# A change to a kernel

A Trainium2 kernel in Tile. Each change is traced through the code before it is run; then its result is given, and at the end why.

## The kernel

This version passes the check below.

~~~python
import math
from contextlib import ExitStack
import concourse.bass as bass
import concourse.tile as tile
from concourse import mybir
from concourse.masks import make_identity, make_upper_triangular
from concourse._compat import with_exitstack
FP = mybir.dt.float32
AF = mybir.ActivationFunctionType
ALU = mybir.AluOpType
AX = mybir.AxisListType
P = 128
NH = 16
DH = 16
LN_EPS = 1e-5
DEN_EPS = 1e-6
def keep_written_order(tc):
    before = {}
    order = mybir.DependencyInfo(mybir.DependencyClass.NoSync, mybir.DependencyReason.DATA)
    for ins in list(tc.nc.cur_bb.bb.instructions):
        if ins.engine in before:
            tc.add_manual_dep(ins, before[ins.engine].name, order, reason="written order")
        before[ins.engine] = ins
@with_exitstack
def kernel_body(
    ctx: ExitStack,
    tc: tile.TileContext,
    x: bass.AP,
    w_attn: bass.AP,
    b_attn: bass.AP,
    w_proj: bass.AP,
    b_proj: bass.AP,
    omega: bass.AP,
    wgT: bass.AP,
    bg: bass.AP,
    wiT: bass.AP,
    woT: bass.AP,
    aT: bass.AP,
    bT: bass.AP,
    cT: bass.AP,
    wmod: bass.AP,
    out: bass.AP,
):
    nc = tc.nc
    B, T, C = x.shape
    KC = C // P
    M = omega.shape[1]
    E = wgT.shape[1]
    ER = aT.shape[1]
    R_ = ER // E
    F = wiT.shape[1]
    NF = F // P
    TB = 512
    NT = TB // P
    NBLK = T // TB
    NG = 4
    HG = NH // NG
    HW = 2 * DH
    CH = 8
    COPY2 = 64
    ONE = 2 * ER
    LR = COPY2 + ONE + ER + 2
    W0, RHO = ONE + ER, ONE + ER + 1
    assert M == P and KC == 2 and C == NH * DH and ONE == 32
    const = ctx.enter_context(tc.tile_pool(name="const", bufs=1))
    work = ctx.enter_context(tc.tile_pool(name="work", bufs=2))
    dram = ctx.enter_context(
        tc.tile_pool(name="dram", bufs=2, space=bass.MemoryType.DRAM)
    )
    psum = ctx.enter_context(tc.tile_pool(name="psum", bufs=5, space=bass.MemoryType.PSUM))
    def mm_tile(name):
        return psum.tile([P, TB], FP, tag="mm", name=name)
    N = B * NBLK
    st = {}
    def load(i, pieces=1):
        b, blk = divmod(i, NBLK)
        xt = work.tile([P, NT, C], FP, tag="xt", name=f"xt{i}", bufs=5)
        src = x[b, blk * TB : (blk + 1) * TB, :].rearrange("(t p) c -> p t c", p=P)
        n = NT // pieces
        for t in range(0, NT, n):
            nc.sync.dma_start(xt[:, t : t + n, :], src[:, t : t + n, :])
        st[i] = {"x": xt}
    w_sb = const.tile([P, KC, 3 * C], FP, name="w_sb")
    wi_sb = const.tile([P, KC, F], FP, name="wi_sb")
    wga_sb = const.tile([P, KC, E + ER], FP, name="wga_sb")
    bg_bc = const.tile([P, E], FP, name="bg_bc")
    bqk = const.tile([P, 4], FP, name="bqk")
    bv_bc = const.tile([P, C], FP, name="bv_bc")
    lb_sb = const.tile([LR, F], FP, name="lb_sb")
    om = const.tile([P, M], FP, name="om")
    wp_g = [const.tile([P, KC, C], FP, name=f"wp_g{b}") for b in range(B)]
    wo_g = [const.tile([P, NF, C], FP, name=f"wo_g{b}") for b in range(B)]
    bp_g = [const.tile([P, C], FP, name=f"bp_g{b}") for b in range(B)]
    modT = const.tile([P, 12, B], FP, name="modT")
    scale1 = const.tile([P, 2, KC, B], FP, name="scale1")
    ct_sb = const.tile([P, KC, B], FP, name="ct_sb")
    nc.sync.dma_start(ct_sb, cT.rearrange("(k p) b -> p k b", p=P))
    load(0, NT)
    wm = []
    for n in range(6):
        wm.append(work.tile([P, KC, C], FP, tag="g", name=f"wm{n}", bufs=NF))
    wmv = wmod.rearrange("(k p) n -> p k n", p=P)
    wav = w_attn.rearrange("(k p) n -> p k n", p=P)
    for n in (0, 1):
        nc.scalar.dma_start(wm[n], wmv[:, :, n * C : (n + 1) * C])
    nc.vector.memset(om, -0.5)
    cs = const.tile([P, KC, B], FP, name="cs")
    sig = const.tile([P, KC, B], FP, name="sig")
    nc.scalar.activation(sig, ct_sb, AF.Exp, scale=-1.0)
    nc.vector.tensor_scalar_add(sig, sig, 1.0)
    nc.vector.reciprocal(sig, sig)
    nc.vector.tensor_mul(cs, ct_sb, sig)
    csb = []
    for b in range(B):
        csb.append(work.tile([P, KC, P], FP, tag="r", name=f"csb{b}"))
        nc.vector.tensor_copy(csb[b], cs[:, :, b : b + 1].to_broadcast([P, KC, P]))
    nc.scalar.dma_start(bqk, b_attn[0 : 2 * C].rearrange("(c p) -> p c", p=P))
    for n in (0, 1):
        nc.scalar.dma_start(w_sb[:, :, n * C : (n + 1) * C], wav[:, :, n * C : (n + 1) * C])
    for j in range(HG):
        nc.sync.dma_start(om[2 * DH * j : 2 * DH * j + DH, :], omega)
    nc.sync.dma_start(w_sb[:, :, 2 * C : 3 * C], wav[:, :, 2 * C : 3 * C])
    nc.sync.dma_start(bv_bc, b_attn[2 * C : 3 * C].partition_broadcast(P))
    load(1)
    ident = const.tile([P, P], FP, name="ident")
    make_identity(nc, ident)
    lnm = const.tile([P, 1], FP, name="lnm")
    nc.vector.memset(lnm, -0.5 * math.log(M))
    mhalf = const.tile([P, NT], FP, name="mhalf")
    nc.vector.memset(mhalf, -0.5)
    causal = const.tile([P, P], FP, name="causal")
    make_upper_triangular(nc, causal, val=1.0, diag=True)
    spread = const.tile([LR, P], FP, name="spread")
    for r0, w in ((0, W0), (COPY2, COPY2 + RHO)):
        nc.vector.tensor_copy(
            spread[r0 : r0 + W0 + 2, :],
            ident[r0 : r0 + W0 + 2, w : w + 1].to_broadcast([W0 + 2, P]),
        )
    tie = const.tile([P, E, E], FP, name="tie")
    nc.vector.memset(tie, 0.0)
    for e in range(1, E):
        nc.vector.memset(tie[:, e, 0:e], 1.0)
    def load_more(s):
        if s == 0:
            for n in (3, 4, 2, 5):
                nc.sync.dma_start(wm[n], wmv[:, :, n * C : (n + 1) * C])
        elif s == 1:
            for b in range(B):
                nc.sync.dma_start(wp_g[b], w_proj.rearrange("(k p) n -> p k n", p=P))
                nc.sync.dma_start(bp_g[b], b_proj.partition_broadcast(P))
        elif s == 4:
            nc.sync.dma_start(wga_sb[:, :, 0:E], wgT.rearrange("(k p) n -> p k n", p=P))
            nc.sync.dma_start(wga_sb[:, :, E : E + ER], aT.rearrange("(k p) n -> p k n", p=P))
            nc.sync.dma_start(bg_bc, bg.partition_broadcast(P))
        elif s == 5:
            nc.sync.dma_start(wo_g[0], woT.rearrange("(k p) n -> p k n", p=P))
        elif s == 6:
            for r0 in (0, COPY2):
                for r1 in (0, ER, 2 * ER):
                    nc.sync.dma_start(lb_sb[r0 + r1 : r0 + r1 + ER, :], bT)
        elif s == 8:
            nc.sync.dma_start(wi_sb, wiT.rearrange("(k p) n -> p k n", p=P))
        elif s == 9:
            nc.sync.dma_start(wo_g[1], woT.rearrange("(k p) n -> p k n", p=P))
        elif s == 11:
            for r0 in (0, COPY2):
                nc.vector.tensor_scalar_mul(
                    lb_sb[r0 : r0 + ER, :], lb_sb[r0 : r0 + ER, :], -1.0
                )
    def columns(which):
        pm = mm_tile(f"pm{which}")
        pmv = pm[:, 0 : 4 * B].rearrange("p (n b) -> p n b", b=B)
        for n in range(4):
            for k in range(KC):
                nc.tensor.matmul(
                    pmv[:, n, :],
                    wm[3 * which + n // 2][:, k, (n % 2) * P : (n % 2 + 1) * P],
                    cs[:, k, :],
                    start=(k == 0),
                    stop=(k == KC - 1),
                )
        nc.vector.tensor_copy(modT[:, 6 * which : 6 * which + 4, :], pmv)
        nc.vector.tensor_scalar_add(
            scale1[:, which], modT[:, 6 * which + 2 : 6 * which + 4, :], 1.0
        )
    def gate(b, gi):
        pg = mm_tile(f"pg{b}_{gi}")
        for k in range(KC):
            nc.tensor.matmul(
                pg[:, 0:C], csb[b][:, k, :], wm[2 + 3 * gi][:, k, :],
                start=(k == 0), stop=(k == KC - 1),
            )
        gt2 = work.tile([P, 2, C], FP, tag="rho", name=f"gate{b}_{gi}", bufs=1)
        sgn, row = gt2[:, 0, :], gt2[:, 1, :]
        nc.vector.tensor_scalar(sgn, pg[:, 0:C], 0.0, 2.0, ALU.is_ge, ALU.mult)
        nc.vector.tensor_scalar_add(sgn, sgn, -1.0)
        nc.vector.tensor_mul(row, pg[:, 0:C], sgn)
        nc.vector.scalar_tensor_tensor(row, row, 0.25, sgn, ALU.max, ALU.mult)
        if gi == 0:
            nc.vector.tensor_mul(
                wp_g[b], wp_g[b], row.unsqueeze(1).to_broadcast([P, KC, C])
            )
            nc.vector.tensor_mul(bp_g[b], bp_g[b], row)
        else:
            for f in range(0, NF, 2):
                nc.vector.tensor_mul(
                    wo_g[b][:, f : f + 2, :], wo_g[b][:, f : f + 2, :],
                    row.unsqueeze(1).to_broadcast([P, 2, C]),
                )
    def ln_stats(src, nm):
        stats = work.tile([P, NT, 6], FP, tag="stats", name=f"stats{nm}")
        mv = work.tile([P, NT, 2], FP, tag="mv", name=f"mv{nm}")
        for t in range(NT):
            nc.vector.bn_stats(stats[:, t, :], src[:, t, :])
            nc.vector.bn_aggr(mv[:, t, :], stats[:, t, :])
        rstd = work.tile([P, NT], FP, tag="rstd", name=f"rstd{nm}")
        nc.vector.tensor_scalar_add(rstd, mv[:, :, 1], LN_EPS)
        nc.gpsimd.tensor_tensor(rstd, rstd, mhalf, ALU.pow)
        return mv, rstd
    def ln_apply(src, mv, rstd, nm):
        xh = work.tile([P, NT, C], FP, tag="xh", name=f"xh{nm}", bufs=1)
        for t in range(NT):
            nc.vector.tensor_scalar(
                xh[:, t, :], src[:, t, :], mv[:, t, 0:1], rstd[:, t : t + 1],
                ALU.subtract, ALU.mult,
            )
        return xh
    def to_channels(src, dst, b, which, nm):
        for k in range(KC):
            pt = mm_tile(f"pt{nm}_{k}")
            for t in range(NT):
                nc.tensor.transpose(
                    pt[:, t * P : (t + 1) * P], src[:, t, k * P : (k + 1) * P], ident
                )
            nc.vector.tensor_scalar(
                dst[:, k, :], pt,
                scale1[:, which, k, b : b + 1],
                modT[:, 6 * which + k, b : b + 1],
                ALU.mult, ALU.add,
            )
    def norm1_stats(i):
        st[i]["ln"] = ln_stats(st[i]["x"], f"a{i}")
    def norm1(i):
        s = st[i]
        s["xh"] = ln_apply(s["x"], *s["ln"], f"a{i}")
    def add_bias(i):
        s = st[i]
        nc.gpsimd.tensor_add(
            s["x"], s["x"], bp_g[i // NBLK][:].unsqueeze(1).to_broadcast([P, NT, C])
        )
    def channels1(i):
        s = st[i]
        s["hT"] = work.tile([P, KC, TB], FP, tag="hT", name=f"hT{i}", bufs=1)
        to_channels(s["xh"], s["hT"], i // NBLK, 0, f"a{i}")
        s["feat"], s["qd"] = {}, {}
    def query_key(i, n):
        s = st[i]
        pq = mm_tile(f"pq{i}_{n}")
        for k in range(KC):
            nc.tensor.matmul(
                pq, w_sb[:, k, n * P : (n + 1) * P], s["hT"][:, k, :],
                start=(k == 0), stop=(k == KC - 1),
            )
        qs = work.tile([P, 2, TB], FP, tag="qs", name=f"qs{i}_{n}")
        nc.vector.tensor_scalar(
            qs[:, 0, :], pq, bqk[:, n : n + 1], 1.0 / math.sqrt(DH), ALU.add, ALU.mult
        )
        nc.scalar.activation(qs[:, 1, :], qs[:, 0, :], AF.Square)
        qd = dram.tile([2 * HG, 2, DH, TB], FP, tag="qd", name=f"qd{i}_{n}", bufs=4)
        nc.sync.dma_start(qd[:, 0], qs[:, 0, :])
        if i == 0:
            nc.scalar.dma_start(qd[:, 1], qs[:, 1, :])
        else:
            nc.sync.dma_start(qd[:, 1], qs[:, 1, :])
        s["qd"][n] = qd
    def reload(i, n, hf):
        side, g = divmod(2 * n + hf, NG)
        f = work.tile([P, TB], FP, tag=f"f{side}{g}", name=f"f{i}_{side}{g}", bufs=1)
        nc.sync.dma_start(f, st[i]["qd"][n][hf * HG : (hf + 1) * HG].rearrange("j s d t -> (j s d) t"))
        st[i]["feat"][side, g] = f
    def values(i, t0, t1):
        s = st[i]
        if t0 == 0:
            s["v"] = work.tile([P, NT, NH, HW], FP, tag="v", name=f"v{i}")
            nc.gpsimd.memset(s["v"][:, :, :, DH:HW], 1.0)
        for t in range(t0, t1):
            pv = mm_tile(f"pv{i}_{t}")
            for k in range(KC):
                nc.tensor.matmul(
                    pv[:, 0:C], s["hT"][:, k, t * P : (t + 1) * P], w_sb[:, k, 2 * C : 3 * C],
                    start=(k == 0), stop=(k == KC - 1),
                )
            nc.vector.tensor_add(
                s["v"][:, t, :, 0:DH],
                pv[:, 0:C].rearrange("p (h d) -> p h d", d=DH),
                bv_bc[:].rearrange("p (h d) -> p h d", d=DH),
            )
    S, R, phi, staged, y = {}, {}, {}, {}, {}
    def features(i, g, side):
        f = st[i]["feat"][side, g]
        pps = []
        for j in range(HG):
            pp = mm_tile(f"pp{i}_{g}{j}{side}")
            rs = slice(2 * DH * j, 2 * DH * (j + 1))
            nc.tensor.matmul(
                pp, om[rs, :], f[rs, :], start=True, stop=True, tile_position=(2 * DH * j, 0)
            )
            pps.append(pp)
        return i, g, side, pps
    def exponentials(i, g, side, pps, j0, j1):
        for j in range(j0, j1):
            ph = work.tile(
                [P, TB], FP, tag=f"phi{side}", name=f"phi{i}_{g}{j}{side}", bufs=2 * HG
            )
            nc.scalar.activation(ph, pps[j], AF.Exp, bias=lnm)
            phi[i, g, side, j] = ph
    def carried(i, t):
        return (i % NBLK, t) != (NBLK - 1, NT - 1)
    def scores(i, g, t):
        ts = slice(t * P, (t + 1) * P)
        q, k = ([phi[i, g, side, j] for j in range(HG)] for side in range(2))
        pa = psum.tile([P, TB], FP, tag="at", name=f"pa{i}_{g}{t}", bufs=2)
        for j in range(HG):
            nc.tensor.matmul(
                pa[:, j * P : (j + 1) * P], k[j][:, ts], q[j][:, ts], start=True, stop=True
            )
        am = work.tile([P, HG, P], FP, tag="am", name=f"am{i}_{g}{t}")
        nc.vector.tensor_mul(
            am, pa[:].rearrange("p (h q) -> p h q", h=HG),
            causal[:].unsqueeze(1).to_broadcast([P, HG, P]),
        )
        kt = None
        if carried(i, t):
            pk = psum.tile([P, TB], FP, tag="at", name=f"pk{i}_{g}{t}", bufs=2)
            for j in range(HG):
                nc.tensor.transpose(pk[:, j * P : (j + 1) * P], k[j][:, ts], ident)
            kt = work.tile([P, HG, M], FP, tag="kt", name=f"kt{i}_{g}{t}")
            if t % 2 == 0:
                nc.scalar.copy(kt[:].rearrange("p h m -> p (h m)"), pk)
            else:
                nc.vector.tensor_copy(kt[:].rearrange("p h m -> p (h m)"), pk)
        staged[i, g, t] = (am, kt)
    def state_and_outputs(i, g, t):
        ts = slice(t * P, (t + 1) * P)
        am, kt = staged.pop((i, g, t))
        fresh = i % NBLK == 0 and t == 0
        bank = psum.tile([P, TB], FP, tag="s", name=f"ps{i}_{g}{t}", bufs=1)
        ps, py, pt = (bank[:, n * P : (n + 1) * P] for n in range(3))
        vs = [st[i]["v"][:, t, g * HG + j, :] for j in range(HG)]
        rows = [slice(j * HW, (j + 1) * HW) for j in range(HG)]
        if kt is not None:
            for j in range(HG):
                nc.tensor.matmul(ps[rows[j], :], vs[j], kt[:, j, :], start=True, stop=True)
        for j in range(HG):
            nc.tensor.matmul(py[rows[j], :], vs[j], am[:, j, :], start=True, stop=fresh)
        if not fresh:
            for j in range(HG):
                nc.tensor.matmul(
                    py[rows[j], :], S[g][:, rows[j]], phi[i, g, 0, j][:, ts],
                    start=False, stop=True,
                )
        if kt is not None:
            new = work.tile([P, M], FP, tag=f"R{g}", name=f"R{i}_{g}{t}")
            if fresh:
                nc.vector.tensor_copy(new, ps)
            else:
                nc.vector.tensor_add(new, ps, R[g])
            R[g] = new
        if t == 0:
            y[g] = work.tile([P, TB], FP, tag="y", name=f"y{i}_{g}")
        nc.vector.tensor_copy(y[g][:, ts], py)
        if t == NT - 1:
            if g == 0:
                st[i]["ydr"] = dram.tile([NG, HG, 2, DH, TB], FP, tag="ydr", name=f"ydr{i}")
            nc.sync.dma_start(st[i]["ydr"][g].rearrange("j s d t -> (j s d) t"), y[g])
        return pt
    def state(i, g, t, pt):
        if not carried(i, t):
            return
        nc.tensor.transpose(pt, R[g], ident)
        new = work.tile([P, P], FP, tag=f"S{g}", name=f"S{i}_{g}{t}")
        nc.scalar.copy(new, pt)
        S[g] = new
    def divide_load(i):
        s = st[i]
        den = work.tile([P, TB // CH], FP, tag="den", name=f"den{i}")
        nc.sync.dma_start(
            den, s["ydr"][:, :, 1, 0, :].rearrange("g j (c t) -> (g j) c t", c=CH)
        )
        num = work.tile([P, KC, TB], FP, tag="num", name=f"num{i}", bufs=1)
        for k in range(KC):
            nc.sync.dma_start(
                num[:, k, :],
                s["ydr"][2 * k : 2 * k + 2, :, 0].rearrange("g j d t -> (g j) d t"),
            )
        s["den"], s["yT"] = den, num
    def divide_invert(i):
        s = st[i]
        den = s["den"]
        nc.vector.tensor_scalar_add(den, den, DEN_EPS)
        nc.vector.reciprocal(den, den)
        rdr = dram.tile([NH, TB], FP, tag="rdr", name=f"rdr{i}")
        nc.sync.dma_start(rdr[:].rearrange("h (c t) -> (h c) t", c=CH), den)
        inv = work.tile([P, KC, TB], FP, tag="inv", name=f"inv{i}", bufs=1)
        for k in range(KC):
            nc.sync.dma_start(
                inv[:, k, :],
                rdr[k * 8 : (k + 1) * 8, :].unsqueeze(1).to_broadcast([8, DH, TB]),
            )
        s["inv"] = inv
    def divide(i):
        s = st[i]
        for k in range(KC):
            nc.vector.tensor_mul(s["yT"][:, k, :], s["yT"][:, k, :], s["inv"][:, k, :])
    def project(i, t0, t1):
        s = st[i]
        for t in range(t0, t1):
            po = mm_tile(f"po{i}_{t}")
            for k in range(KC):
                nc.tensor.matmul(
                    po[:, 0:C], s["yT"][:, k, t * P : (t + 1) * P], wp_g[i // NBLK][:, k, :],
                    start=(k == 0), stop=(k == KC - 1),
                )
            nc.vector.tensor_add(s["x"][:, t, :], po[:, 0:C], s["x"][:, t, :])
    def norm2_stats(i):
        st[i]["ln"] = ln_stats(st[i]["x"], f"f{i}")
    def norm2(i):
        st[i]["xh"] = ln_apply(st[i]["x"], *st[i]["ln"], f"f{i}")
    def channels2(i):
        h2 = work.tile([P, KC, TB], FP, tag="h2", name=f"h2_{i}", bufs=1)
        to_channels(st[i]["xh"], h2, i // NBLK, 1, f"f{i}")
        st[i]["h2"] = h2
    def router(i):
        s = st[i]
        pr = mm_tile(f"pr{i}")
        prv = pr[:, 0 : NT * (E + ER)].rearrange("p (t n) -> p t n", n=E + ER)
        for t in range(NT):
            for k in range(KC):
                nc.tensor.matmul(
                    prv[:, t, :], s["h2"][:, k, t * P : (t + 1) * P], wga_sb[:, k, :],
                    start=(k == 0), stop=(k == KC - 1),
                )
        lo = work.tile([P, NT, E, R_], FP, tag="lo", name=f"lo{i}")
        nc.vector.tensor_copy(
            lo[:].rearrange("p t e r -> p t (e r)"), prv[:, :, E : E + ER]
        )
        sc = work.tile([P, NT, E], FP, tag="sc", name=f"sc{i}")
        nc.vector.tensor_add(
            sc, prv[:, :, 0:E], bg_bc[:].unsqueeze(1).to_broadcast([P, NT, E])
        )
        red = work.tile([P, NT, 1], FP, tag="red", name=f"red{i}")
        nc.vector.tensor_reduce(red, sc, AX.X, ALU.max)
        nc.vector.tensor_tensor(sc, sc, red[:].to_broadcast([P, NT, E]), ALU.subtract)
        nc.scalar.activation(sc, sc, AF.Exp)
        s["lo"], s["sc"] = lo, sc
    def choose(i):
        s = st[i]
        lo, sc = s["lo"], s["sc"]
        los = work.tile([P, NT, LR], FP, tag="los", name=f"los{i}")
        nc.gpsimd.memset(los, 0.0)
        tot = work.tile([P, NT, 1], FP, tag="tot", name=f"tot{i}")
        nc.vector.tensor_reduce(tot, sc, AX.X, ALU.add)
        nc.vector.reciprocal(tot, tot)
        nc.vector.tensor_mul(sc, sc, tot[:].to_broadcast([P, NT, E]))
        other = sc[:].unsqueeze(2).to_broadcast([P, NT, E, E])
        own = sc[:].unsqueeze(3).to_broadcast([P, NT, E, E])
        gt = work.tile([P, NT, E, E], FP, tag="gt", name=f"gt{i}")
        eq = work.tile([P, NT, E, E], FP, tag="eq", name=f"eq{i}")
        nc.vector.tensor_tensor(gt, other, own, ALU.is_gt)
        nc.vector.tensor_tensor(eq, other, own, ALU.is_equal)
        nc.vector.tensor_mul(eq, eq, tie[:].unsqueeze(1).to_broadcast([P, NT, E, E]))
        nc.vector.tensor_add(gt, gt, eq)
        rank = work.tile([P, NT, E], FP, tag="rank", name=f"rank{i}")
        nc.vector.tensor_reduce(rank, gt, AX.X, ALU.add)
        sel = work.tile([P, 2, NT, E], FP, tag="sel", name=f"sel{i}")
        for sl in range(2):
            nc.vector.scalar_tensor_tensor(
                sel[:, sl], rank, float(sl), sc, ALU.is_equal, ALU.mult
            )
        wt = work.tile([P, 2, NT, 1], FP, tag="wt", name=f"wt{i}")
        nc.vector.tensor_reduce(wt[:, :, :, 0], sel, AX.X, ALU.add)
        is2 = work.tile([P, NT, E], FP, tag="is2", name=f"is2{i}")
        nc.vector.tensor_scalar(is2, rank, 1.0, None, ALU.is_equal)
        nc.vector.tensor_mul(sel[:, 1], is2, wt[:, 0].to_broadcast([P, NT, E]))
        for r0, sl in ((0, 0), (ER, 1), (ONE, 0)):
            nc.vector.tensor_mul(
                los[:, :, r0 : r0 + ER].rearrange("p t (e r) -> p t e r", r=R_),
                lo, sel[:, sl].unsqueeze(3).to_broadcast([P, NT, E, R_]),
            )
        nc.vector.tensor_copy(los[:, :, W0 : W0 + 1], wt[:, 0])
        inv = work.tile([P, NT, 1], FP, tag="iw", name=f"iw{i}")
        nc.vector.reciprocal(inv, wt[:, 0])
        nc.vector.tensor_mul(los[:, :, RHO : RHO + 1], wt[:, 1], inv)
        nc.vector.tensor_copy(los[:, :, COPY2:LR], los[:, :, 0 : LR - COPY2])
        s["los"] = los
    def low_rank(i):
        s = st[i]
        pl = mm_tile(f"pl{i}")
        for t in range(NT):
            nc.tensor.transpose(pl[0:LR, t * P : (t + 1) * P], s["los"][:, t, :], ident)
        lT = work.tile([LR, TB], FP, tag="lT", name=f"lT{i}", bufs=1)
        nc.scalar.copy(lT, pl[0:LR, :])
        s["lT"] = lT
    def weigh(i):
        s = st[i]
        pw = []
        for sl in range(2):
            pw.append(mm_tile(f"pw{i}_{sl}"))
            rs = slice(COPY2 * sl + ONE, COPY2 * sl + W0 + 2)
            nc.tensor.matmul(
                pw[sl], spread[rs, :], s["lT"][rs, :],
                start=True, stop=True, tile_position=(COPY2 * sl + ONE, 0),
            )
        for k in range(KC):
            nc.vector.tensor_mul(s["h2"][:, k, :], s["h2"][:, k, :], pw[0])
        rho = work.tile([P, TB], FP, tag="rho", name=f"rho{i}", bufs=1)
        nc.scalar.copy(rho, pw[1])
        s["rho"], s["g"], s["pair"] = rho, [], {}
    def hidden(i, n):
        s = st[i]
        pair = []
        for f in (2 * n, 2 * n + 1):
            ph = mm_tile(f"ph{i}_{f}")
            for k in range(KC):
                nc.tensor.matmul(
                    ph, wi_sb[:, k, f * P : (f + 1) * P], s["h2"][:, k, :],
                    start=(k == 0), stop=False, skip_group_check=True,
                )
            pair.append([f, ph, COPY2 * (f % 2), None])
        for f, ph, r0, _ in pair:
            rs = slice(r0 + ONE, r0 + ONE + ER)
            nc.tensor.matmul(
                ph, lb_sb[rs, f * P : (f + 1) * P], s["lT"][rs, :],
                start=False, stop=True, skip_group_check=True, tile_position=(r0 + ONE, 0),
            )
        for e in pair:
            e[3] = work.tile([P, TB], FP, tag="r", name=f"r{i}_{e[0]}")
            nc.scalar.activation(e[3], e[1], AF.Relu)
        s["pair"][n] = pair
    def second(i, n):
        s = st[i]
        pair = s["pair"].pop(n)
        for f, ph, r0, _ in pair:
            rs = slice(r0, r0 + ONE)
            nc.tensor.matmul(
                ph, lb_sb[rs, f * P : (f + 1) * P], s["lT"][rs, :],
                start=False, stop=True, skip_group_check=True, tile_position=(r0, 0),
            )
        for f, ph, _, r in pair:
            g = work.tile([P, TB], FP, tag="g", name=f"g{i}_{f}", bufs=NF)
            nc.vector.scalar_tensor_tensor(g, ph, 0.0, s["rho"], ALU.max, ALU.mult)
            nc.gpsimd.tensor_add(g, g, r)
            s["g"].append(g)
    def finish(i, t):
        s = st[i]
        po = mm_tile(f"pf{i}_{t}")
        for f in range(NF):
            nc.tensor.matmul(
                po[:, 0:C], s["g"][f][:, t * P : (t + 1) * P], wo_g[i // NBLK][:, f, :],
                start=(f == 0), stop=(f == NF - 1),
            )
        nc.vector.tensor_add(s["x"][:, t, :], po[:, 0:C], s["x"][:, t, :])
    def store(i):
        b, blk = divmod(i, NBLK)
        nc.sync.dma_start(
            out[b, blk * TB : (blk + 1) * TB, :].rearrange("(t p) c -> p t c", p=P),
            st.pop(i)["x"],
        )
    def finish_last(i):
        b, blk = divmod(i, NBLK)
        s = st.pop(i)
        banks = [mm_tile(f"pf{i}_{n}") for n in range(NT)]
        for f0, f1 in ((0, NF - 2), (NF - 2, NF)):
            for t in range(NT):
                po = banks[t][:, 0:C]
                for f in range(f0, f1):
                    nc.tensor.matmul(
                        po, s["g"][f][:, t * P : (t + 1) * P], wo_g[b][:, f, :],
                        start=(f == 0), stop=(f == NF - 1), skip_group_check=True,
                    )
                if f1 == NF:
                    nc.vector.tensor_add(s["x"][:, t, :], po, s["x"][:, t, :])
                    r0 = blk * TB + t * P
                    nc.sync.dma_start(out[b, r0 : r0 + P, :], s["x"][:, t, :])
    norm1_stats(0)
    columns(0)
    norm1(0)
    channels1(0)
    query_key(0, 0)
    query_key(0, 2)
    for n, hf in ((0, 0), (2, 0), (0, 1), (2, 1)):
        reload(0, n, hf)
    values(0, 0, NT)
    query_key(0, 1)
    query_key(0, 3)
    for n, hf in ((1, 0), (3, 0), (1, 1), (3, 1)):
        reload(0, n, hf)
    norm1_stats(1)
    norm1(1)
    channels1(1)
    for side in range(2):
        exponentials(*features(0, 0, side), 0, HG)
    scores(0, 0, 0)
    STEPS = NG * NT
    def before(i, s):
        a, p, q = i + 1, i - 1, i - 2
        if a < N:
            if s in (0, 2, 12, 14):
                query_key(a, {0: 0, 2: 2, 12: 1, 14: 3}[s])
            elif s in (1, 3, 13, 15):
                for hf in range(2):
                    reload(a, {1: 0, 3: 2, 13: 1, 15: 3}[s], hf)
            elif s == 4:
                values(a, 0, 2)
            elif s == 8:
                values(a, 2, 4)
        if a + 1 < N and s == 15:
            channels1(a + 1)
        if i == 0:
            if s in (5, 7):
                gate((s - 5) // 2, 0)
            elif s == 9:
                columns(1)
        if i == 1 and s in (3, 5):
            gate((s - 3) // 2, 1)
        if 0 <= q:
            if s in (1, 3, 5):
                hidden(q, (s + 1) // 2)
            elif s in (7, 9, 11, 13):
                finish(q, (s - 7) // 2)
                if s == 13:
                    store(q)
        if 0 <= p < N:
            if s == 6:
                project(p, 0, NT)
            elif s == 8:
                channels2(p)
            elif s == 10:
                router(p)
            elif s == 13:
                low_rank(p)
            elif s == 14:
                weigh(p)
            elif s == 15:
                hidden(p, 0)
    def behind(i, s):
        p, q = i - 1, i - 2
        if 0 <= q and s in (1, 3, 5):
            second(q, (s + 1) // 2)
        if 0 <= p < N:
            if s == 1:
                divide_invert(p)
            elif s == 4:
                divide(p)
            elif s == 6:
                norm2_stats(p)
            elif s == 7:
                norm2(p)
            elif s == 10:
                choose(p)
            elif s == 15:
                second(p, 0)
        if i + 2 < N:
            if s == 3:
                load(i + 2)
            elif s == 10:
                norm1_stats(i + 2)
            elif s == 13:
                norm1(i + 2)
        if i + 1 < N and s == 14:
            if i == 0:
                add_bias(0)
            add_bias(i + 1)
        if i < N and s == STEPS - 1:
            divide_load(i)
        if i == 0:
            load_more(s)
    for i in range(N):
        for s in range(STEPS):
            before(i, s)
            g, t = divmod(s, NT)
            ni, ns = (i, s + 1) if s + 1 < STEPS else (i + 1, 0)
            pt = state_and_outputs(i, g, t)
            if t % 2 == 0:
                gi, gg = (i, g + 1) if g + 1 < NG else (i + 1, 0)
                if gi < N:
                    quad = features(gi, gg, t // 2)
                    exponentials(*quad, 0, 2)
            if ni < N:
                scores(ni, *divmod(ns, NT))
            state(i, g, t, pt)
            if t % 2 == 0 and gi < N:
                exponentials(*quad, 2, HG)
            behind(i, s)
    p, q = N - 1, N - 2
    hidden(q, 1)
    divide_invert(p)
    hidden(q, 2)
    second(q, 1)
    hidden(q, 3)
    second(q, 2)
    divide(p)
    project(p, 0, NT)
    second(q, 3)
    norm2_stats(p)
    norm2(p)
    finish(q, 0)
    channels2(p)
    finish(q, 1)
    router(p)
    choose(p)
    finish(q, 2)
    finish(q, 3)
    store(q)
    low_rank(p)
    weigh(p)
    for n in range(NF // 2):
        hidden(p, n)
        if n:
            second(p, n - 1)
    second(p, NF // 2 - 1)
    finish_last(p)
    keep_written_order(tc)
def kernel(**inputs):
    import numpy as _np
    import concourse.bacc as _bacc
    import concourse.tile as _tile
    from concourse import mybir as _mybir
    from concourse.bass_utils import run_bass_kernel_spmd as _run
    a = {k: _np.asarray(v) for k, v in inputs.items()}
    lora_a, lora_b = a["L0_ffn_A"], a["L0_ffn_B"]
    laid = {
        "x": a["L0_attn_x"],
        "w_attn": a["L0_attn_W_attn"],
        "b_attn": a["L0_attn_b_attn"],
        "w_proj": a["L0_attn_W_proj"],
        "b_proj": a["L0_attn_b_proj"],
        "omega": a["L0_attn_omega"],
        "wgT": a["L0_ffn_Wg"].T,
        "bg": a["L0_ffn_bg"],
        "wiT": a["L0_ffn_Wi"].T,
        "woT": a["L0_ffn_Wo"].T,
        "aT": lora_a.reshape(-1, lora_a.shape[-1]).T,
        "bT": lora_b.transpose(0, 2, 1).reshape(-1, lora_b.shape[1]),
        "cT": a["L0_c"].T,
        "wmod": a["L0_wmod"],
    }
    nc = _bacc.Bacc("TRN2", target_bir_lowering=False, num_devices=1)
    arrays, args = {}, []
    for name, v in laid.items():
        v = _np.ascontiguousarray(v)
        arrays[f"in_{name}_dram"] = v
        args.append(
            nc.dram_tensor(
                f"in_{name}_dram", v.shape, _mybir.dt.from_np(v.dtype), kind="ExternalInput"
            ).ap()
        )
    shape = a["L0_attn_x"].shape
    args.append(
        nc.dram_tensor("out_0_dram", shape, _mybir.dt.float32, kind="ExternalOutput").ap()
    )
    with _tile.TileContext(nc) as tc:
        kernel_body(tc, *args)
    r = _run(nc, [arrays], core_ids=[0])
    return r.results[0]["out_0_dram"]
~~~

## The check

Each version is built for the chip and then run in the instruction-level simulator with its race detector on. The run must end, and the outputs must be finite and agree with the reference within bounds. A version can fail by a data race, a semaphore race, a deadlock, NaN or inf, wrong values, a read of memory that it has not written, or a refusal by the build. The simulator fills memory that was never written with NaN and refuses most reads of bytes that still belong to an earlier tile. Tile gives a tile its slot at its first write; tiles of one tag take their slots in the order in which the code first writes them, while other ready work may be reordered; a deadlock over slots is found when the kernel is built.

## Change 1, to the kernel above

~~~diff
--- before.py
+++ after.py
@@ -57,6 +57,7 @@
     HG = NH // NG
     HW = 2 * DH
     CH = 8
+    CG = P // 4
     COPY2 = 64
     ONE = 2 * ER
     LR = COPY2 + ONE + ER + 2
@@ -128,8 +129,16 @@
     nc.vector.memset(lnm, -0.5 * math.log(M))
     mhalf = const.tile([P, NT], FP, name="mhalf")
     nc.vector.memset(mhalf, -0.5)
-    causal = const.tile([P, P], FP, name="causal")
-    make_upper_triangular(nc, causal, val=1.0, diag=True)
+    tri = work.tile([P, P], FP, tag="am", name="tri")
+    make_upper_triangular(nc, tri, val=1.0, diag=True)
+    causal = const.tile([P, HG, P], FP, name="causal")
+    for c in range(4):
+        for j in range(HG):
+            nc.vector.tensor_copy(
+                causal[c * CG : (c + 1) * CG, j, :], tri[(c ^ j) * CG : ((c ^ j) + 1) * CG, :]
+            )
+    pa = psum.tile([P, TB], FP, tag="pa", name="pa", bufs=1)
+    nc.vector.memset(pa, 0.0)
     spread = const.tile([LR, P], FP, name="spread")
     for r0, w in ((0, W0), (COPY2, COPY2 + RHO)):
         nc.vector.tensor_copy(
@@ -190,7 +199,7 @@
                 pg[:, 0:C], csb[b][:, k, :], wm[2 + 3 * gi][:, k, :],
                 start=(k == 0), stop=(k == KC - 1),
             )
-        gt2 = work.tile([P, 2, C], FP, tag="rho", name=f"gate{b}_{gi}", bufs=1)
+        gt2 = work.tile([P, 2, C], FP, tag="am" if gi else "rho", name=f"gate{b}_{gi}", bufs=2 if gi else 1)
         sgn, row = gt2[:, 0, :], gt2[:, 1, :]
         nc.vector.tensor_scalar(sgn, pg[:, 0:C], 0.0, 2.0, ALU.is_ge, ALU.mult)
         nc.vector.tensor_scalar_add(sgn, sgn, -1.0)
@@ -202,11 +211,14 @@
             )
             nc.vector.tensor_mul(bp_g[b], bp_g[b], row)
         else:
-            for f in range(0, NF, 2):
-                nc.vector.tensor_mul(
-                    wo_g[b][:, f : f + 2, :], wo_g[b][:, f : f + 2, :],
-                    row.unsqueeze(1).to_broadcast([P, 2, C]),
-                )
+            rows_g[b] = row
+    rows_g = {}
+    def gate_wo(b, f0, f1):
+        for f in range(f0, f1, 2):
+            nc.vector.tensor_mul(
+                wo_g[b][:, f : f + 2, :], wo_g[b][:, f : f + 2, :],
+                rows_g[b].unsqueeze(1).to_broadcast([P, 2, C]),
+            )
     def ln_stats(src, nm):
         stats = work.tile([P, NT, 6], FP, tag="stats", name=f"stats{nm}")
         mv = work.tile([P, NT, 2], FP, tag="mv", name=f"mv{nm}")
@@ -261,7 +273,10 @@
                 pq, w_sb[:, k, n * P : (n + 1) * P], s["hT"][:, k, :],
                 start=(k == 0), stop=(k == KC - 1),
             )
-        qs = work.tile([P, 2, TB], FP, tag="qs", name=f"qs{i}_{n}")
+        tag = {1: "inv", 3: "h2"}.get(n, "qs") if i == 0 else "qs"
+        qs = work.tile(
+            [P, 2, TB], FP, tag=tag, name=f"qs{i}_{n}", bufs=2 if tag == "qs" else 1
+        )
         nc.vector.tensor_scalar(
             qs[:, 0, :], pq, bqk[:, n : n + 1], 1.0 / math.sqrt(DH), ALU.add, ALU.mult
         )
@@ -278,24 +293,28 @@
         f = work.tile([P, TB], FP, tag=f"f{side}{g}", name=f"f{i}_{side}{g}", bufs=1)
         nc.sync.dma_start(f, st[i]["qd"][n][hf * HG : (hf + 1) * HG].rearrange("j s d t -> (j s d) t"))
         st[i]["feat"][side, g] = f
-    def values(i, t0, t1):
-        s = st[i]
-        if t0 == 0:
+    def values(i, t):
+        s = st[i]
+        if t == 0:
             s["v"] = work.tile([P, NT, NH, HW], FP, tag="v", name=f"v{i}")
             nc.gpsimd.memset(s["v"][:, :, :, DH:HW], 1.0)
-        for t in range(t0, t1):
-            pv = mm_tile(f"pv{i}_{t}")
+        pv = mm_tile(f"pv{i}_{t}")
+        wv = w_sb[:, :, 2 * C : 3 * C].rearrange("p k (g j d) -> p k j g d", j=HG, d=DH)
+        for j in range(HG):
             for k in range(KC):
-                nc.tensor.matmul(
-                    pv[:, 0:C], s["hT"][:, k, t * P : (t + 1) * P], w_sb[:, k, 2 * C : 3 * C],
-                    start=(k == 0), stop=(k == KC - 1),
-                )
-            nc.vector.tensor_add(
-                s["v"][:, t, :, 0:DH],
-                pv[:, 0:C].rearrange("p (h d) -> p h d", d=DH),
-                bv_bc[:].rearrange("p (h d) -> p h d", d=DH),
-            )
-    S, R, phi, staged, y = {}, {}, {}, {}, {}
+                for c in range(4):
+                    t0 = t * P + (c ^ j) * CG
+                    nc.tensor.matmul(
+                        pv[c * CG : (c + 1) * CG, j * HG * DH : (j + 1) * HG * DH],
+                        s["hT"][:, k, t0 : t0 + CG], wv[:, k, j],
+                        start=(k == 0), stop=(k == KC - 1),
+                    )
+        nc.vector.tensor_add(
+            s["v"][:, t, :, 0:DH].rearrange("p (g j) d -> p j g d", j=HG),
+            pv[:, 0:C].rearrange("p (j g d) -> p j g d", j=HG, d=DH),
+            bv_bc[:].rearrange("p (g j d) -> p j g d", j=HG, d=DH),
+        )
+    S, R, phi, staged, y, due = {}, {}, {}, {}, {}, []
     def features(i, g, side):
         f = st[i]["feat"][side, g]
         pps = []
@@ -307,8 +326,8 @@
             )
             pps.append(pp)
         return i, g, side, pps
-    def exponentials(i, g, side, pps, j0, j1):
-        for j in range(j0, j1):
+    def exponentials(i, g, side, pps):
+        for j in range(HG):
             ph = work.tile(
                 [P, TB], FP, tag=f"phi{side}", name=f"phi{i}_{g}{j}{side}", bufs=2 * HG
             )
@@ -317,30 +336,31 @@
     def carried(i, t):
         return (i % NBLK, t) != (NBLK - 1, NT - 1)
     def scores(i, g, t):
-        ts = slice(t * P, (t + 1) * P)
         q, k = ([phi[i, g, side, j] for j in range(HG)] for side in range(2))
-        pa = psum.tile([P, TB], FP, tag="at", name=f"pa{i}_{g}{t}", bufs=2)
-        for j in range(HG):
-            nc.tensor.matmul(
-                pa[:, j * P : (j + 1) * P], k[j][:, ts], q[j][:, ts], start=True, stop=True
-            )
+        for u in range(4):
+            for c in range(4):
+                j, t0 = c ^ u, t * P + u * CG
+                nc.tensor.matmul(
+                    pa[c * CG : (c + 1) * CG, j * P + u * CG : (j + 1) * P],
+                    k[j][:, t0 : t0 + CG], q[j][:, t0 : (t + 1) * P],
+                    start=True, stop=True,
+                )
         am = work.tile([P, HG, P], FP, tag="am", name=f"am{i}_{g}{t}")
-        nc.vector.tensor_mul(
-            am, pa[:].rearrange("p (h q) -> p h q", h=HG),
-            causal[:].unsqueeze(1).to_broadcast([P, HG, P]),
-        )
+        nc.vector.tensor_mul(am, pa[:].rearrange("p (h q) -> p h q", h=HG), causal)
         kt = None
         if carried(i, t):
-            pk = psum.tile([P, TB], FP, tag="at", name=f"pk{i}_{g}{t}", bufs=2)
+            pk = psum.tile([P, TB], FP, tag="pk", name=f"pk{i}_{g}{t}", bufs=1)
             for j in range(HG):
-                nc.tensor.transpose(pk[:, j * P : (j + 1) * P], k[j][:, ts], ident)
+                for c in range(4):
+                    t0 = t * P + (c ^ j) * CG
+                    nc.tensor.transpose(
+                        pk[c * CG : (c + 1) * CG, j * P : (j + 1) * P],
+                        k[j][:, t0 : t0 + CG], ident,
+                    )
             kt = work.tile([P, HG, M], FP, tag="kt", name=f"kt{i}_{g}{t}")
-            if t % 2 == 0:
-                nc.scalar.copy(kt[:].rearrange("p h m -> p (h m)"), pk)
-            else:
-                nc.vector.tensor_copy(kt[:].rearrange("p h m -> p (h m)"), pk)
+            nc.scalar.copy(kt[:].rearrange("p h m -> p (h m)"), pk)
         staged[i, g, t] = (am, kt)
-    def state_and_outputs(i, g, t):
+    def outputs(i, g, t):
         ts = slice(t * P, (t + 1) * P)
         am, kt = staged.pop((i, g, t))
         fresh = i % NBLK == 0 and t == 0
@@ -366,6 +386,7 @@
             else:
                 nc.vector.tensor_add(new, ps, R[g])
             R[g] = new
+            due.append((i, g, t, pt))
         if t == 0:
             y[g] = work.tile([P, TB], FP, tag="y", name=f"y{i}_{g}")
         nc.vector.tensor_copy(y[g][:, ts], py)
@@ -373,14 +394,15 @@
             if g == 0:
                 st[i]["ydr"] = dram.tile([NG, HG, 2, DH, TB], FP, tag="ydr", name=f"ydr{i}")
             nc.sync.dma_start(st[i]["ydr"][g].rearrange("j s d t -> (j s d) t"), y[g])
-        return pt
-    def state(i, g, t, pt):
-        if not carried(i, t):
-            return
-        nc.tensor.transpose(pt, R[g], ident)
-        new = work.tile([P, P], FP, tag=f"S{g}", name=f"S{i}_{g}{t}")
-        nc.scalar.copy(new, pt)
-        S[g] = new
+    def state():
+        for i, g, t, pt in due:
+            for c in range(4):
+                cs_ = slice(c * CG, (c + 1) * CG)
+                nc.tensor.transpose(pt[cs_, :], R[g][:, cs_], ident)
+            new = work.tile([P, P], FP, tag=f"S{g}", name=f"S{i}_{g}{t}")
+            nc.scalar.copy(new, pt)
+            S[g] = new
+        due.clear()
     def divide_load(i):
         s = st[i]
         den = work.tile([P, TB // CH], FP, tag="den", name=f"den{i}")
@@ -436,10 +458,13 @@
         prv = pr[:, 0 : NT * (E + ER)].rearrange("p (t n) -> p t n", n=E + ER)
         for t in range(NT):
             for k in range(KC):
-                nc.tensor.matmul(
-                    prv[:, t, :], s["h2"][:, k, t * P : (t + 1) * P], wga_sb[:, k, :],
-                    start=(k == 0), stop=(k == KC - 1),
-                )
+                for c in range(4):
+                    t0 = t * P + c * CG
+                    nc.tensor.matmul(
+                        prv[c * CG : (c + 1) * CG, t, :],
+                        s["h2"][:, k, t0 : t0 + CG], wga_sb[:, k, :],
+                        start=(k == 0), stop=(k == KC - 1),
+                    )
         lo = work.tile([P, NT, E, R_], FP, tag="lo", name=f"lo{i}")
         nc.vector.tensor_copy(
             lo[:].rearrange("p t e r -> p t (e r)"), prv[:, :, E : E + ER]
@@ -586,112 +611,126 @@
     columns(0)
     norm1(0)
     channels1(0)
+    query_key(0, 2)
     query_key(0, 0)
-    query_key(0, 2)
-    for n, hf in ((0, 0), (2, 0), (0, 1), (2, 1)):
+    for n, hf in ((2, 0), (0, 0), (2, 1), (0, 1)):
         reload(0, n, hf)
-    values(0, 0, NT)
+    query_key(0, 3)
     query_key(0, 1)
-    query_key(0, 3)
-    for n, hf in ((1, 0), (3, 0), (1, 1), (3, 1)):
+    for n, hf in ((3, 0), (1, 0), (3, 1), (1, 1)):
         reload(0, n, hf)
+    for t in range(NT):
+        values(0, t)
     norm1_stats(1)
     norm1(1)
-    channels1(1)
-    for side in range(2):
-        exponentials(*features(0, 0, side), 0, HG)
+    for g, side in ((0, 1), (0, 0)):
+        exponentials(*features(0, g, side))
     scores(0, 0, 0)
-    STEPS = NG * NT
-    def before(i, s):
+    exponentials(*features(0, 1, 1))
+    PAIRS = NG * NT // 2
+    def run_full(i, k):
         a, p, q = i + 1, i - 1, i - 2
+        if 0 <= q:
+            if k < 3:
+                hidden(q, k + 1)
+            elif k < 7:
+                if k == 3:
+                    project(p, 0, NT)
+                    norm2_stats(p)
+                elif k == 4:
+                    channels2(p)
+                finish(q, k - 3)
+                if k == 6:
+                    store(q)
+        elif 0 <= p:
+            if k == 3:
+                project(p, 0, NT)
+                norm2_stats(p)
+            elif k == 4:
+                channels2(p)
+        if 0 <= p < N:
+            if k == 6:
+                low_rank(p)
+            elif k == 7:
+                weigh(p)
+                hidden(p, 0)
         if a < N:
-            if s in (0, 2, 12, 14):
-                query_key(a, {0: 0, 2: 2, 12: 1, 14: 3}[s])
-            elif s in (1, 3, 13, 15):
-                for hf in range(2):
-                    reload(a, {1: 0, 3: 2, 13: 1, 15: 3}[s], hf)
-            elif s == 4:
-                values(a, 0, 2)
-            elif s == 8:
-                values(a, 2, 4)
-        if a + 1 < N and s == 15:
-            channels1(a + 1)
+            if k == 0:
+                channels1(a)
+            elif k in (1, 2, 5, 7):
+                query_key(a, {1: 2, 2: 0, 5: 3, 7: 1}[k])
         if i == 0:
-            if s in (5, 7):
-                gate((s - 5) // 2, 0)
-            elif s == 9:
+            if k in (2, 3):
+                gate(k - 2, 0)
+            elif k == 4:
                 columns(1)
-        if i == 1 and s in (3, 5):
-            gate((s - 3) // 2, 1)
-        if 0 <= q:
-            if s in (1, 3, 5):
-                hidden(q, (s + 1) // 2)
-            elif s in (7, 9, 11, 13):
-                finish(q, (s - 7) // 2)
-                if s == 13:
-                    store(q)
+        if 0 <= q and k < 3:
+            second(q, k + 1)
+        if 0 <= p and k == 7:
+            second(p, 0)
+    def amid(i, k):
+        a, p = i + 1, i - 1
         if 0 <= p < N:
-            if s == 6:
-                project(p, 0, NT)
-            elif s == 8:
-                channels2(p)
-            elif s == 10:
-                router(p)
-            elif s == 13:
-                low_rank(p)
-            elif s == 14:
-                weigh(p)
-            elif s == 15:
-                hidden(p, 0)
-    def behind(i, s):
-        p, q = i - 1, i - 2
-        if 0 <= q and s in (1, 3, 5):
-            second(q, (s + 1) // 2)
-        if 0 <= p < N:
-            if s == 1:
+            if k == 0:
                 divide_invert(p)
-            elif s == 4:
+            elif k == 2:
                 divide(p)
-            elif s == 6:
-                norm2_stats(p)
-            elif s == 7:
+            elif k == 3:
                 norm2(p)
-            elif s == 10:
-                choose(p)
-            elif s == 15:
-                second(p, 0)
+        if a < N:
+            for kk, n, hf in ((2, 2, 0), (2, 2, 1), (3, 0, 0), (3, 0, 1), (6, 3, 0), (6, 3, 1), (7, 1, 0), (7, 1, 1)):
+                if kk == k:
+                    reload(a, n, hf)
+        if i == 1:
+            if k in (0, 1):
+                gate(k, 1)
+            if 1 <= k <= 6:
+                gate_wo((k - 1) // 3, *((0, 2), (2, 4), (4, 8))[(k - 1) % 3])
+    def behind(i, k):
+        a, p = i + 1, i - 1
+        if 0 <= p < N and k == 5:
+            choose(p)
         if i + 2 < N:
-            if s == 3:
+            if k == 1:
                 load(i + 2)
-            elif s == 10:
+            elif k == 6:
                 norm1_stats(i + 2)
-            elif s == 13:
+            elif k == 7:
                 norm1(i + 2)
-        if i + 1 < N and s == 14:
+        if a < N and k == 6:
             if i == 0:
                 add_bias(0)
-            add_bias(i + 1)
-        if i < N and s == STEPS - 1:
+            add_bias(a)
+        if i < N and k == PAIRS - 1:
             divide_load(i)
-        if i == 0:
-            load_more(s)
+    def chunk_at(n):
+        i, n = divmod(n, NG * NT)
+        return i, *divmod(n, NT)
+    TOTAL = N * NG * NT
     for i in range(N):
-        for s in range(STEPS):
-            before(i, s)
-            g, t = divmod(s, NT)
-            ni, ns = (i, s + 1) if s + 1 < STEPS else (i + 1, 0)
-            pt = state_and_outputs(i, g, t)
-            if t % 2 == 0:
-                gi, gg = (i, g + 1) if g + 1 < NG else (i + 1, 0)
-                if gi < N:
-                    quad = features(gi, gg, t // 2)
-                    exponentials(*quad, 0, 2)
-            if ni < N:
-                scores(ni, *divmod(ns, NT))
-            state(i, g, t, pt)
-            if t % 2 == 0 and gi < N:
-                exponentials(*quad, 2, HG)
-            behind(i, s)
+        for k in range(PAIRS):
+            n = (i * PAIRS + k) * 2
+            run_full(i, k)
+            state()
+            scores(*chunk_at(n + 1))
+            if k == 5 and i:
+                router(i - 1)
+            outputs(*chunk_at(n))
+            gi, gg = divmod(n // NT + 1 + k % 2, NG)
+            quad = features(gi, gg, k % 2) if gi < N else None
+            amid(i, k)
+            state()
+            if quad:
+                exponentials(*quad)
+            if 3 <= k < 7 and i + 1 < N:
+                values(i + 1, k - 3)
+            if n + 2 < TOTAL:
+                scores(*chunk_at(n + 2))
+            outputs(*chunk_at(n + 1))
+            if i == 0:
+                load_more(2 * k)
+                load_more(2 * k + 1)
+            behind(i, k)
     p, q = N - 1, N - 2
     hidden(q, 1)
     divide_invert(p)
~~~

### Trace

1. The diff, in order.
 - `CG = P // 4` = 32.
 - `tri` is a [P,P] tile under tag `am`. `causal` grows to [P,HG,P]. A persistent PSUM tile `pa` (tag `pa`, bufs=1) is zeroed.
 - `gate`: for `gi`=1 the tile `gt2` moves from tag `rho` to `am`, bufs=2. Its `row` is stored in `rows_g[b]`, and `gate_wo` reads it later.
 - `query_key`: block 0 puts `qs` of n=1 under `inv` and n=3 under `h2`.
 - `values`: one t per call, 32-row output quadrants, token blocks permuted by `c ^ j`.
 - `exponentials` loses its range. `scores` writes quadrants of `pa`; `pk` gets its own tag.
 - `state_and_outputs` becomes `outputs` with a `due` list. `state` transposes R in four pieces. `router` is split by quadrant.
 - The schedule is rewritten in pairs: `run_full`, `amid`, `behind`.

2. PSUM banks. `mm` takes 5, `pa` 1, `pk` 1 and `s` 1, which makes 8 of 8.

3. Does the quadrant layout keep the sums right? For j=1, c=0, `causal` takes tri rows 32..63. `values` puts tokens 32..63 in partitions 0..31 for head j=1. `pk` uses the same `(c ^ j) * CG`. `scores` with u=1, c=0 gives j=1 and t0 = t*128+32, the same token block. Every operand summed over partitions carries one permutation, and the columns of `v` are brought to `p j g d` on all three operands of the add. The values agree.

4. Are all cells of `pa` defined? At u=3 only columns 96..127 of a head are written. Columns 0..95 hold the memset zero or nothing later, since each (c, j) pair always maps to the same u = c^j. The mask is zero there. Finite zeros are multiplied, so this closes.

5. Do the open accumulation groups clear each other? In `values`, k=0 starts quadrants 0..3 and k=1 finishes them before the next j starts. The Trainium skill's PSUM page says a `first_mm` clears the bank only on the quadrants written, so the four groups are independent. `router` has the same nesting per t.

6. Pending `state`. Each `outputs` may append to `due`. A `state()` stands before the next `outputs` both in mid-pair and at the head of the next pair. S[g] is therefore renewed before its next reader, and the single `s` bank has its last accessor before its next tile.

7. Feature and phi slots. At odd k, side 1 of group G+2 takes phi slots from group G, whose last key reader is `scores(n+1)` with t=3, earlier in that pair. At even k, side 0 of G+1 replaces G-1, whose `outputs` are past. Reload n=2 at k=2 precedes `features(a,0,1)` at k=5, and n=0 at k=3 precedes k=6. With 4 `mm` tiles held across `amid`, `gate` adds one, giving 5 of 5. These all close.

8. SBUF growth is 1536 bytes, from `causal`. With NF=8, B=2, ER=16, E=4 (E is not printed):
 - Constants: w 6144, wi 8192, wga 160, bg 16, bqk 16, bv 1024, lb 4096, om 512, wp 4096, wo 16384, bp 2048, modT/scale1/ct/cs/sig 176, ident 512, lnm and mhalf 20, causal 2048, spread 512, tie 64. Sum 46020.
 - Work: xt 20480, g 16384, r 4096, rho 2048, LN statistics 288, xh+hT 8192, qs 8192, f 16384, v 16384, phi 32768, am+kt 8192, R+S+y 12288, den 512, num+inv+h2 12288, router and choice tiles 5984, lT 2048. Sum 166528.
 - Total 212548 against about 208 KiB. Rounding the small tiles to 32 bytes adds about 250. It fits narrowly, if E is 4.

9. How long do the tiles of tag `am` live? The tag has 2 slots. `tri` is read only by the `causal` copies and then frees its slot. The normal pattern is am(n) and am(n+1). The new members are `gate(0,1)` and `gate(1,1)`, written in `amid` at i=1, k=0 and k=1. Their readers are `gate_wo((k - 1) // 3, ...)`: b=0 at k=1,2,3 and b=1 at k=4,5,6. So the gate-0 tile lives from k=0 to k=3, and the gate-1 tile from k=1 to k=6.

10. Trip i=1, k=0, n=16. `scores(17)` has written am17, and `outputs(16)` reads am16. `gate(0,1)` takes the slot of am16. Then `scores(18)` needs a slot for am18. Does this already lock? am17 is read by the TensorE matmuls of `outputs(17)`, and those do not need am18. TensorE passes the `pa` and `pk` work of chunk 18 and reaches `py` of chunk 17, so am17 frees and am18 takes its slot. One slot suffices, with less overlap.

11. Trip i=1, k=1, n=18. am19 follows once `outputs(18)` has read am18, by the same argument. Now `amid` runs `gate(1,1)`, whose first write is the VectorE `tensor_scalar(sgn, ...)`. Gate 0 holds one slot and am19 the other. am19 is released by TensorE in `outputs(19)`. The way there goes through the `scores(20)` matmuls and the `state` transposes, whose VectorE producers stand before the gate. TensorE gets through, and gate 1 takes the second slot.

12. Next in that same pair, `scores(*chunk_at(n + 2))` writes am20 with `nc.vector.tensor_mul(am, ...)`. Both slots now belong to gate tiles. Gate 0 still has readers: `gate_wo(0,2,4)` at k=2 and `gate_wo(0,4,8)` at k=3, both VectorE instructions written after the am20 multiply. `keep_written_order` makes each instruction depend on the one before it on the same engine, so they cannot move ahead of the multiply. The am20 multiply waits for a slot that only its own successors release. Gate 1's slot is no help, since its last reader is at k=6.

13. Could the gate-0 tile be released earlier? `row` is `gt2[:, 1, :]`, a view of the tile, and release waits for all accessors of the tile. Only `gate_wo(0,0,2)` comes before the am20 write; two of its three reads remain. `bufs=2 if gi else 1` gives no third slot. The old code scaled all of `wo_g` inside `gate` and used `rho`, so no row stayed alive.

14. Remaining places. `inv` and `h2` in block 0 hold `qs` tiles whose DMA readers are issued at once, long before those tags' next tiles. `xh` is written by `norm1(i+2)` at k=7 and read by `channels1` at the next k=0; `norm2` at k=3 is followed by `channels2` at k=4. Neither holds a slot across a later claim.

15. Weighing. The new layout and PSUM use hold in the arithmetic. The narrow SBUF sum is a possible refusal but does not exceed the limit. The `am` cycle at block 1, pair 1 is certain on every schedule that keeps the written order, so the forecast is that scheduling finds no slot for am20 and reports a deadlock at build.

Verdict before the run: it deadlocks (chance of passing: 4 in 100).

### Result

The version deadlocked.

~~~text
DeadlockException: Deadlock detected!
Tile am1_10_2115 (needed by I-2116, InstTensorTensor from kernel.py::349) is waiting for a slot of tag 'am' of pool 'work' (bufs=2); all of that tag's slots are held by gate0_1_1928, gate1_1_2079.
If the tiles on a line above must be live at the same time, raise bufs= for their tag or give some of them another tag.
  line 801, in kernel: with _tile.TileContext(nc) as tc:
~~~

## Trying a fix

Step 12 already found this fault. The blocked tile am1_10_2115 is am20, chunk (1, 1, 0); the holders gate0_1_1928 and gate1_1_2079 are the rows for b=0 and b=1 in the two `am` slots. The remaining `gate_wo(0, ...)` reads come later on VectorE. The rows need a tag free through k=6: `rho`, one row at a time.

~~~diff
--- before.py
+++ after.py
@@ -200,5 +200,5 @@
                 start=(k == 0), stop=(k == KC - 1),
             )
-        gt2 = work.tile([P, 2, C], FP, tag="am" if gi else "rho", name=f"gate{b}_{gi}", bufs=2 if gi else 1)
+        gt2 = work.tile([P, 2, C], FP, tag="rho", name=f"gate{b}_{gi}", bufs=1)
         sgn, row = gt2[:, 0, :], gt2[:, 1, :]
         nc.vector.tensor_scalar(sgn, pg[:, 0:C], 0.0, 2.0, ALU.is_ge, ALU.mult)
@@ -683,6 +683,6 @@
                     reload(a, n, hf)
         if i == 1:
-            if k in (0, 1):
-                gate(k, 1)
+            if k in (0, 4):
+                gate(k // 4, 1)
             if 1 <= k <= 6:
                 gate_wo((k - 1) // 3, *((0, 2), (2, 4), (4, 8))[(k - 1) % 3])
~~~

In block 1, gate 0 now holds `rho` from k=0 to k=3 and gate 1 from k=4 to k=6; `weigh(0)` first claims it at k=7, as `hidden(0, 0)` claims `r` from `csb`. Tag `am` keeps only chunk tiles after `tri`. No tag grows. At k=4 `pg` is the fifth `mm` tile beside four feature tiles, as before at k=1. The remaining risk is a later fault in the new layout that the deadlock hid, or the narrow SBUF total. Chance of passing: 83 in 100.

The patched version was refused by the build.

~~~text
DOES NOT COMPILE: (Matmult: I-462)Source Kernel "kernel:"File "kernel.py",line 356 [INTERNAL_ERROR] [NCC_IBIR151] PSUM partition on transpose matrix multiplication outputs must be 0, got partition 32 instead!
[cut]
~~~

### A second try, on top of the first

The run shows the slot deadlock gone; another fault that it hid now shows. NCC_IBIR151 (I-462, line 356) wants a transpose's PSUM output at partition 0 but got 32. In `scores`, the transpose into `pk[c * CG : (c + 1) * CG, ...]` starts at c * 32, so c=1 gives 32. The change split the full-height transpose there. `state` makes the same slip with `pt[cs_, :]`, and the cut message need not list it. Both need 32-row outputs in four column tiles without transpose mode. An ordinary matmul supplies that: `lhsT.T @ rhs` with the data slice as `lhsT` and `ident` as `rhs` gives the same 32 x 128 block. It keeps the permutation `c ^ j`. The remaining transposes, in `to_channels` and `low_rank`, start at partition 0.

~~~diff
--- before.py
+++ after.py
@@ -354,7 +354,8 @@
                 for c in range(4):
                     t0 = t * P + (c ^ j) * CG
-                    nc.tensor.transpose(
+                    nc.tensor.matmul(
                         pk[c * CG : (c + 1) * CG, j * P : (j + 1) * P],
                         k[j][:, t0 : t0 + CG], ident,
+                        start=True, stop=True,
                     )
             kt = work.tile([P, HG, M], FP, tag="kt", name=f"kt{i}_{g}{t}")
@@ -399,5 +400,7 @@
             for c in range(4):
                 cs_ = slice(c * CG, (c + 1) * CG)
-                nc.tensor.transpose(pt[cs_, :], R[g][:, cs_], ident)
+                nc.tensor.matmul(
+                    pt[cs_, :], R[g][:, cs_], ident, start=True, stop=True
+                )
             new = work.tile([P, P], FP, tag=f"S{g}", name=f"S{i}_{g}{t}")
             nc.scalar.copy(new, pt)
~~~

Ordinary matmuls into 32-row outputs already stand in `py` and `ps` of the passing kernel, so the refused form is gone. Each new product is a complete group with `start=True`, and in the `s` bank `py` has finished its sums before `state` clears the bits. Slots and space are unchanged. The remaining risks are another verifier rule, such as on the strided `wv` operand, or wrong values in the layout that no run has yet tested. Chance of passing: 84 in 100.

The patched version passed the check.

The run confirms that both faults are gone and that the new layout gives values within bounds; the patched version was not run on a chip. The patch cures both faults. It gives up the early `gate(1, 1)`, now at k=4, and transpose mode in `scores` and `state`. The `state` hunk was not tested alone, so its need is shown by the rule only. The second try says that both places need 32-row outputs; that is false for `state`, whose four pieces are in order: the first kernel's `nc.tensor.transpose(pt, R[g], ident)` starts at partition 0 and gives the same block. The printed code shows no further place to mend.

## Why change 1 failed

Slots: the code and the first message give the rule. A slot frees only after all accessors of its tile, and `keep_written_order` forbids a later reader to pass a waiting instruction on its engine. The first kernel did all scaling inside `gate`, so no row outlived the call.

Transposes: the build's rule, given by the second message, is that a transpose must write PSUM from partition 0. The first kernel's transposes all covered their partitions from 0. An ordinary matmul may start at partition 32, as `py` and `ps` show.

On a chip. The build stops while the instructions are being ordered, so no program exists and nothing reaches a chip.

The trace in hindsight. The forecast was right, and by the real cause. Step 12 decided it, on the groundwork of steps 9 to 11. In step 13, "two of its three reads remain" holds if it counts `gate_wo` calls, as step 12 does; those two calls issue three multiplies.

Step 8 rested on a guessed E; its sums recount to 46020, 166528 and 212548. The patched version keeps the larger `causal`, so its pass settles the doubt about space. It also keeps the permuted `values`, the mask, the persistent `pa` and the key permutation, so its pass supports steps 3 and 4.

The trace missed a second fault. Steps 3 and 15 judged the quadrants by their arithmetic, which holds, and did not ask whether a transpose may write to partition 32. The deadlock hid that refusal until the first try.

To carry over. When a temporary moves into a rotating tag and its readers are deferred to later steps, list that tag's later first writes up to the last reader, and check under per-engine written order that a slot frees before each one. When an output is split over partition quadrants, check too that each instruction form may start there; a float32 TensorE transpose, as here, must write PSUM from partition 0.
